# A change to a kernel

A Trainium2 kernel in raw Bass. Each change is traced through the code before it is run; then its result is given, and at the end why.

## The inputs

From the reference program:

~~~python
kernel_name = 'mk_prb_d1_jaxref_r8_5b982f'
~~~

The reference program's inputs, by name, type and shape:

~~~text
L0_attn_x: float32 [2, 512, 512]
L0_attn_wq_w: float32 [512, 512]
L0_attn_wq_b: float32 [512]
L0_attn_wk_w: float32 [16, 512]
L0_attn_wk_b: float32 [16]
L0_attn_wv_w: float32 [16, 512]
L0_attn_wv_b: float32 [16]
L0_attn_wo_w: float32 [512, 512]
L0_attn_wo_b: float32 [512]
L0_ffn_w_gate: float32 [8, 170, 64]
L0_ffn_w_up: float32 [8, 170, 64]
L0_ffn_w_down: float32 [8, 64, 170]
~~~

## The kernel

This version passes the check below. Parts that the changes do not touch are left out, as marked.

~~~python
import numpy as np
import concourse.bass as bass
from concourse import mybir
from contextlib import ExitStack
FP32 = mybir.dt.float32
BF16 = mybir.dt.bfloat16
FP16 = mybir.dt.float16
ALU = mybir.AluOpType
ACT = mybir.ActivationFunctionType
AX = mybir.AxisListType
P = 128
B, T, D = 2, 512, 512
TOK = B * T
NT = TOK // P
TT = T // P
DC = D // P
H, HD = 32, 16
VW = 2 * HD
J, OD, HID = 8, D // 8, 170
F = J * HID
MF = -(-F // P)
FL = F - (MF - 1) * P
GH = 4
NG = B * H // GH
GB = NG // B
GW = GH * T
NB = T // 32
PAIRS = [(0, 0), (0, 1), (0, 2), (1, 0), (1, 1), (2, 0)]
BANDS = len(PAIRS) * HD
ROWS = BANDS + 2
KV = BANDS + HD
QSLOTS = 2
Q_BANK = 2
TAIL = 5
SLOTS = 4
BLOCKS = [(kc, t) for kc in range(TT) for t in range(kc, TT)]
NBLK = len(BLOCKS)
WIDTH = [(TT - kc) * P for kc in range(TT)]
START = [GH * sum(WIDTH[:kc]) for kc in range(TT)]
PW = GH * sum(WIDTH)
DIAG = [s for s, (kc, t) in enumerate(BLOCKS) if kc == t]
QB = 32
NQ = T // QB
VISITS = [[(6, 0, 0), (0, 0, 14 * QB), (5, 1, 0), (1, 1, 12 * QB)], [(4, 0, 0), (2, 0, 10 * QB)], [(7, 0, 0), (3, 1, 0)]]
NV = len(VISITS)
VISIT_AT = {0: 0, 3: 1, 6: 2}
DOWN_BANK = 7
EARLY = 2
MDT_AT = {6: (0, 3), 7: (3, 6), 8: (6, 9), 9: (9, MF)}
ROWS_AT = {10 + 2 * (NV * g + v): (g, v) for g in range(EARLY) for v in range(NV)}
MAXIMA_EARLY = {17: 0}
BY_ACT = (2, 3)
BUILT = [0, DC, 2 * DC - len(BY_ACT), 3 * DC - 2 * len(BY_ACT)]
EXPANDED_AT = {2: (0, 0), 3: (0, 1), 4: (1, 0), 5: (1, 1)}
DOWN_EVEN = [{4: (0, 1), 5: (1, 2), 6: (2, 3), 8: (3, 4), 9: (4, 5)},
             {1: (5, 6), 2: (6, 7), 4: (7, 8), 5: (8, 9), 6: (9, 10), 7: (10, MF)}]
DOWN_ODD = [{0: (0, 1), 1: (1, 2), 2: (2, 3), 4: (3, 4), 5: (4, 5), 6: (5, 6), 8: (6, 7), 9: (7, 8)},
            {0: (8, 9), 1: (9, 10), 2: (10, MF)}]
DOWN_STEPS = 3 * NT // 2
DOWN_ADDED = {3 * j + a: (2 * j + b - 1, n) for j in range(NT // 2) for a, b, n in ((1, 1, 2), (3, 2, 0))}
MAXIMA_AT = 3
SUMS_AT = 3
SUMS_BANK = 6
OUT_BANK = 7
OUT_AT = {k: [(s, k - DOWN_STEPS, c) for c, s in enumerate((4, 6, 8)) if k - DOWN_STEPS < TT]
             + [(1, k - DOWN_STEPS - 1, DC - 1) for _ in range(k > DOWN_STEPS)] for k in range(DOWN_STEPS, NG + 1)}
LATE_AT = {NG - 2: [(4, 4, 0), (5, 4, 1), (6, 5, 0), (7, 5, 1), (8, 6, 0), (9, 6, 1)],
           NG - 1: [(0, 7, 0), (2, 7, 1)],
           NG: [(0, 4, 2), (2, 5, 2), (4, 6, 2), (5, 7, 2)]}
TILE_SETS = (slice(0, 2), slice(2, TT), slice(TT, NT))
LOADED = [0, 1, 2, 3, 4, 4, 5, 5]
KEEP_WARM = 5
EPS = 1e-5
WARM_UPS = 19
XS = 1024.0
HS = 0.125
MASKED = -1e30
def build(nc, x, wqT, wkvT, woT, bq, bkv, bo, wg, wu, wd, signs, bands, out):
    ctx = ExitStack()
    with ctx:
        def sb(name, shape, dt=FP32):
            return ctx.enter_context(nc.sbuf_tensor(name, shape, dt))
        def sem(name):
            return ctx.enter_context(nc.semaphore(name))
# ... lines 85 to 100 left out
        signs_sb = sb("signs_sb", [P, 2, DC, J])
        bands_sb = sb("bands_sb", [BANDS, 2])
        raw = sb("raw", [P, max(3 * F, SLOTS * GW // 2)])
        qstack = raw[0:ROWS, 0:SLOTS * GW // 2].bitcast(BF16)
        mgu = sb("mgu", [P, 2, DC, F], FP16)
        mg, mu = mgu[:, 0], mgu[:, 1]
# ... lines 107 to 115 left out
        kvf = early[0:KV, 2 * D:2 * D + TOK]
        kfirst = early[0:BANDS, TT * D:TT * D + TOK // 2].bitcast(BF16)
        krest = early[0:BANDS, TT * D + TOK // 2:TT * D + TOK // 2 + TOK]
        kcast = early[0:BANDS, TT * D + 3 * TOK // 2:TT * D + 2 * TOK].bitcast(BF16)
        kstack = sb("kstack", [ROWS, TOK], BF16)
        v_sb = sb("v_sb", [P, NT, VW])
# ... lines 122 to 141 left out
        identb = sb("identb", [P, P], BF16)
        pick = sb("pick", [P, QB], BF16)
        maskq = sb("maskq", [P, 2 * QB], BF16)
        negm = sb("negm", [P, 2, NQ])
        mparts = sb("mparts", [P, 2, 2, NQ], BF16)
        mrows = sb("mrows", [2 * NQ, 2, P], BF16)
        rden = sb("rden", [P, 2, NB])
        ps = ctx.enter_context(nc.psum_tensor("ps", [P, 8, 512], FP32))
        q_dram = nc.dram_tensor("q_parts", [3, D, TOK], BF16, kind="Internal").ap()
        m_dram = nc.dram_tensor("minus_maxima", [NG, GH, 2, T], BF16, kind="Internal").ap()
# ... lines 152 to 175 left out
        mrow_ld = [sem("mrow_ld0"), sem("mrow_ld1")]
        rows_ready, rows_used, m1_ready, mparts_ready = sem("rows_ready"), sem("rows_used"), sem("m1_ready"), sem("mparts_ready")
        mt_ready, mt_read, cols_ready, exp_ready = sem("mt_ready"), sem("mt_read"), sem("cols_ready"), sem("exp_ready")
        sel_ready, pv_ready, turned_ready, rden_ready, mean_ready, attnT_ready = (
# ... lines 180 to 183 left out
        def _(sp):
            x_t = x.rearrange("(n p) d -> p n d", p=P)
            def load_x(i):
                tiles = slice(LOADED.index(i), LOADED.index(i) + LOADED.count(i))
                sp.dma_start(x_sb[:, tiles, :], x_t[:, tiles, :]).then_inc(x_ld[i], 16)
            def load_raw(i, w):
                sp.dma_start(raw[:, i * F:(i + 1) * F], w).then_inc(raw_ld[i], 16)
            def store_high(u):
                b, m = u // DC, u % DC
                sp.wait_ge(q1_ready, u + 1)
                sp.dma_start(q_dram[0, m * P:(m + 1) * P, b * T:(b + 1) * T], qhigh[:, u, :]).then_inc(q_out[u], 16)
            def store_low(u):
                b, m = u // DC, u % DC
                sp.wait_ge(q2_ready, u + 1)
                sp.wait_ge(q3_ready, u + 1)
                sp.dma_start(q_dram[1:3, m * P:(m + 1) * P, b * T:(b + 1) * T].rearrange("r p t -> p r t"),
                             qlow[:, u % QSLOTS]).then_inc(q_out[u], 16)
# ... lines 201 to 213 left out
            def load_stack(g):
                sp.wait_ge(q_out[g // 2], 32)
                for r, (part, _) in enumerate(PAIRS):
                    sp.dma_start(
                        qstack[r * HD:(r + 1) * HD, (g % SLOTS) * GW:(g % SLOTS + 1) * GW].rearrange("d (h t) -> d h t", h=GH),
                        q_dram[part, (g % GB) * GH * HD:(g % GB + 1) * GH * HD, (g // GB) * T:(g // GB + 1) * T]
                        .rearrange("(h d) t -> d h t", d=HD)).then_inc(stack_ld[g % 2], 16)
            def load_maxima(g):
                sp.wait_ge(mt_read, g + 1)
                sp.dma_start(m_dram[g].rearrange("h r (s q) -> (r s) h q", q=QB),
                             mrows[:, g % 2, :].rearrange("s (h q) -> s h q", h=GH)).then_inc(mrow_st[g % 2], 16)
                sp.wait_ge(mrow_st[g % 2], 16 * (g // 2 + 1))
                sp.dma_start(qstack[BANDS:ROWS, (g % SLOTS) * GW:(g % SLOTS + 1) * GW].rearrange("r (h x) -> r h x", h=GH),
                             m_dram[g].rearrange("h r x -> r h x")).then_inc(mrow_ld[g % 2], 16)
            out_t = out.rearrange("(n p) d -> p n d", p=P)
            def store(t):
                sp.wait_ge(y_ready, t + 1)
                sp.dma_start(out_t[:, t, :], x_sb[:, t, :]).then_inc(y_out, 16)
# ... lines 232 to 238 left out
            store_low(2)
            sp.wait_ge(stack_ld[0], 16 * len(PAIRS))
            load_stack(2)
            store_low(3)
            sp.wait_ge(stack_ld[1], 16 * len(PAIRS))
            load_stack(3)
            for u in range(4, B * DC):
                store_low(u)
            load_maxima(0)
            for k in range(NG + 1):
                if SLOTS <= k + 3 < NG:
                    sp.wait_ge(cols_ready, NBLK * k)
                    load_stack(k + 3)
                if k + 1 < NG:
# ... lines 253 to 259 left out
        def _(pool):
# ... lines 261 to 265 left out
            pool.wait_ge(filled, 8)
            nc.gpsimd.memset(kstack[BANDS:ROWS, :], 1.0).then_inc(filled, 1)
            pool.wait_ge(filled, 9)
            for m in (identf, ident16, identb):
                nc.gpsimd.affine_select(out=m[:], in_=m[:], compare_op=ALU.not_equal, fill=1.0, base=0,
                                        pattern=[[-1, P]], channel_multiplier=1).then_inc(consts, 1)
            nc.gpsimd.affine_select(out=pick[:], in_=pick[:], compare_op=ALU.not_equal, fill=1.0, base=0,
                                    pattern=[[-1, QB]], channel_multiplier=1).then_inc(consts, 1)
            nc.gpsimd.affine_select(out=maskq[0:QB, :], in_=maskq[0:QB, :], compare_op=ALU.is_ge, fill=MASKED, base=0,
                                    pattern=[[-1, 2 * QB]], channel_multiplier=1).then_inc(consts, 1)
            def rsqrt(t):
                pool.wait_ge(vare_ready, t.stop)
                nc.gpsimd.tensor_tensor(rstd[:, t], vare[:, t], half[:, t], ALU.pow).then_inc(rstd_ready, t.stop - t.start)
            def q_third(u):
                pool.wait_ge(qr_ready, u + 1)
                pool.wait_ge(q2_ready, u + 1)
                nc.gpsimd.tensor_tensor(qlow[:, u % QSLOTS, 1, :], qrest[u], qlow[:, u % QSLOTS, 0, :],
                                        ALU.subtract).then_inc(q3_ready, 1)
            for t in TILE_SETS:
                rsqrt(t)
            pool.wait_ge(bo_ld, 16)
            def hidden_low(m, b, rows):
                n = 2 * m + b
                pool.wait_ge(hid_ready, n + 1)
                pool.wait_ge(hhi_ready, n + 1)
                cols = slice(b * T, (b + 1) * T)
                nc.gpsimd.tensor_tensor(hbuf[0:rows, 1, m, cols], hid[0:rows, b, :],
                                        hbuf[0:rows, 0, m, cols], ALU.subtract).then_inc(hlo_ready, 1)
            pool.wait_ge(xn_ready, NT)
            for m in range(MF):
# ... lines 296 to 304 left out
            def zero_above(g, s):
                kc = BLOCKS[s][0]
                corner = (probs[g % 2][:, START[kc]:START[kc] + GH * WIDTH[kc]]
                          .rearrange("p (h w) -> p h w", h=GH)[:, :, 0:P])
                pool.wait_ge(exp_ready, NBLK * g + s + 1)
                nc.gpsimd.affine_select(out=corner, in_=corner, compare_op=ALU.is_ge, fill=0.0, base=0,
                                        pattern=[[0, GH], [1, P]], channel_multiplier=-1).then_inc(sel_ready, 1)
            def divide(g):
                pool.wait_ge(rden_ready, g + 1)
                if g >= 4:
                    pool.wait_ge(attnT_ready, g // 2 - 1)
                src = turned[:, g % 2, :].rearrange("p (n r) -> p n r", n=NB)[:, :, 0:HD]
                dst = means[:, g // 2 % 2, :].rearrange("p (n r) -> p n r", n=NB)[:, :, g % 2 * HD:(g % 2 + 1) * HD]
                nc.gpsimd.tensor_tensor(dst, src, rden[:, g % 2, :].unsqueeze(2).to_broadcast([P, NB, HD]),
                                        ALU.mult).then_inc(mean_ready, 1)
# ... lines 320 to 329 left out
        def _(act):
# ... lines 331 to 337 left out
            def q_first(u):
                act.wait_ge(q_ready, u + 1)
                nc.scalar.activation(qhigh[:, u, :], ps[:, Q_BANK + u % DC, :], ACT.Identity,
                                     bias=bq_sb[:, u % DC:u % DC + 1]).then_inc(q1_ready, 1)
            def q_second(u):
                act.wait_ge(qr_ready, u + 1)
                if u >= QSLOTS:
                    act.wait_ge(q_out[u - QSLOTS], 32)
                nc.scalar.activation(qlow[:, u % QSLOTS, 0, :], qrest[u], ACT.Copy).then_inc(q2_ready, 1)
            def kv_full(b):
                act.wait_ge(k_ready, b + 1)
                nc.scalar.activation(kvf[:, b * T:(b + 1) * T], ps[0:KV, 6 + b, :], ACT.Identity,
                                     bias=bkv_sb[:, 0:1]).then_inc(kf_ready, 1)
            def k_first():
                act.wait_ge(kf_ready, B)
                nc.scalar.activation(kfirst, kvf[0:BANDS], ACT.Copy).then_inc(k1_ready, 1)
            def k_cast():
                act.wait_ge(kr_ready, 1)
                nc.scalar.activation(kcast, krest, ACT.Copy).then_inc(kc_ready, 1)
            def turned_x(n):
                act.wait_ge(xt_ready, n + 1)
                src = ps[:, n % 2, :].rearrange("p (c q) -> p c q", c=DC)
                nc.scalar.activation(xnT[:, :, n * P:(n + 1) * P], src, ACT.Copy).then_inc(xnT_ready, 1)
            def x_high(b):
                t = slice(b * T, (b + 1) * T)
                act.wait_ge(xnT_ready, (b + 1) * TT)
                for c in range(DC):
                    nc.scalar.activation(xhi[:, c, t], xnT[:, c, t], ACT.Copy, scale=XS).then_inc(xhi_ready, 1)
            def down_sum():
                act.wait_ge(raw_ld[2], 16)
                nc.scalar.activation(md[:, 0, :], raw[:, 2 * F:3 * F], ACT.Abs, accum_out=wsum[:, 2:3]).then_inc(wsum_act, 1)
            def expand(c, kind, dst, ks):
                for k in ks:
                    j = (2 * c) ^ k
                    last = nc.scalar.activation(dst[:, c, k * HID:(k + 1) * HID], tern[:, j * HID:(j + 1) * HID], ACT.Copy,
                                                scale=signs_sb[:, kind, c, k:k + 1])
                if ks[-1] == J - 1:
                    last.then_inc(built_act, 1)
            def expand_down(n):
                if n in EXPANDED_AT:
                    c, part = EXPANDED_AT[n]
                    act.wait_ge(tern_done, 3)
                    expand(BY_ACT[c], 1, md, range(part * J // 2, (part + 1) * J // 2))
# ... lines 381 to 397 left out
            for b in range(B):
                kv_full(b)
            def sigmoid(m, b, rows):
                n = 2 * m + b
                act.wait_ge(gate_ready, n + 1)
                nc.scalar.activation(sig[0:rows, b, :], ps[0:rows, 2 * b, :], ACT.Sigmoid,
                                     scale=gscale[0:rows, 0:1]).then_inc(sig_ready, 1)
            def hidden_high(m, b, rows):
                n = 2 * m + b
                cols = slice(b * T, (b + 1) * T)
                act.wait_ge(hid_ready, n + 1)
                nc.scalar.activation(hbuf[0:rows, 0, m, cols], hid[0:rows, b, :],
                                     ACT.Copy).then_inc(hhi_ready, 1)
# ... lines 411 to 419 left out
            def copy_down(m):
                rows = P if m < MF - 1 else FL
                act.wait_ge(mdt_ready, m + 1)
                nc.scalar.activation(mdT[0:rows, m, :], ps[0:rows, 4 + m % 4, 0:D // 2].bitcast(FP16),
                                     ACT.Copy).then_inc(mdT_ready[0], 1)
# ... lines 425 to 440 left out
            def exponent(g, s):
                kc, t = BLOCKS[s]
                dst = (probs[g % 2][:, START[kc]:START[kc] + GH * WIDTH[kc]]
                       .rearrange("p (h w) -> p h w", h=GH)[:, :, (t - kc) * P:(t - kc + 1) * P])
                act.wait_ge(cols_ready, NBLK * g + s + 1)
                if s == 0 and g >= 2:
                    act.wait_ge(pv_ready, g - 1)
                nc.scalar.activation(dst, ps[:, 4 + s % 2, :].rearrange("p (h q) -> p h q", h=GH), ACT.Exp,
                                     scale=float(HD) ** -0.5).then_inc(exp_ready, 1)
            act.wait_ge(built, BUILT[3])
            act.wait_ge(up_ready, 2 * MF)
# ... lines 452 to 455 left out
        def _(dve):
            def statistics(t):
                for n in range(t.start, t.stop):
                    dve.wait_ge(x_ld[LOADED[n]], 16)
                    nc.vector.bn_stats(stats[:, n, :], x_sb[:, n, :]).then_inc(stats_done, 1)
                for n in range(t.start, t.stop):
                    dve.wait_ge(stats_done, n + 1)
                    nc.vector.bn_aggr(mv[:, n, :], stats[:, n, :]).then_inc(mv_done, 1)
                dve.wait_ge(mv_done, t.stop)
                nc.vector.tensor_scalar(vare[:, t], mv[:, t, 1], EPS, None, ALU.add).then_inc(vare_ready, t.stop - t.start)
            def normalise(t):
                dve.wait_ge(rstd_ready, t.stop)
                for n in range(t.start, t.stop):
                    if n >= TT:
                        dve.wait_ge(xt_ready, n - TT + 1)
                    nc.vector.tensor_scalar(xn[:, n % TT, :], x_sb[:, n, :], mv[:, n, 0:1], rstd[:, n:n + 1],
                                            ALU.subtract, ALU.mult).then_inc(xn_ready, 1)
            def x_low(b):
                dve.wait_ge(xnT_ready, (b + 1) * TT)
                dve.wait_ge(xhi_ready, (b + 1) * DC)
                t = slice(b * T, (b + 1) * T)
                for c in range(DC):
                    last = nc.vector.scalar_tensor_tensor(out=xlo[:, c, t], in0=xnT[:, c, t], scalar=XS,
                                                          in1=xhi[:, c, t], op0=ALU.mult, op1=ALU.subtract)
                last.then_inc(xlo_ready, 1)
            def q_rest(u):
                dve.wait_ge(q1_ready, u + 1)
                nc.vector.scalar_tensor_tensor(out=qrest[u], in0=ps[:, Q_BANK + u % DC, :], scalar=bq_sb[:, u % DC:u % DC + 1],
                                               in1=qhigh[:, u, :], op0=ALU.add, op1=ALU.subtract).then_inc(qr_ready, 1)
            def k_rest():
                dve.wait_ge(k1_ready, 1)
                nc.vector.scalar_tensor_tensor(out=krest, in0=kfirst, scalar=bands_sb[:, 0:1], in1=kvf[0:BANDS],
                                               op0=ALU.mult, op1=ALU.add).then_inc(kr_ready, 1)
            def k_stack():
                dve.wait_ge(kc_ready, 1)
                nc.vector.scalar_tensor_tensor(out=kstack[0:BANDS, :], in0=kcast, scalar=bands_sb[:, 1:2], in1=krest,
                                               op0=ALU.mult, op1=ALU.add).then_inc(kstack_ready, 1)
            def v_copy(b):
                dve.wait_ge(v_ready, b + 1)
                nc.vector.tensor_copy(v_sb[:, b * TT:(b + 1) * TT, 0:HD],
                                      ps[:, 4, b * TT * HD:(b + 1) * TT * HD].rearrange("p (t d) -> p t d", t=TT)).then_inc(vsb_ready, 1)
            def negatives(w):
                if w:
                    dve.wait_ge(built, BUILT[w])
                if w == 2:
                    dve.wait_ge(built_act, len(BY_ACT))
                nc.vector.tensor_scalar(neg[:], raw[:, w * F:(w + 1) * F], nthr[:, w:w + 1], None,
                                        ALU.is_lt).then_inc(neg_done, 1)
            def ternary(w):
                dve.wait_ge(neg_done, w + 1)
                nc.vector.scalar_tensor_tensor(out=tern[:], in0=raw[:, w * F:(w + 1) * F], scalar=thr[:, w:w + 1], in1=neg[:],
                                               op0=ALU.is_gt, op1=ALU.subtract).then_inc(tern_done, 1)
                dve.wait_ge(tern_done, w + 1)
            def expand(c, kind, dst, ks=range(J)):
                for k in ks:
                    j = (2 * c) ^ k
                    last = nc.vector.tensor_scalar(dst[:, c, k * HID:(k + 1) * HID], tern[:, j * HID:(j + 1) * HID],
                                                   signs_sb[:, kind, c, k:k + 1], None, ALU.mult)
                if ks[-1] == J - 1:
                    last.then_inc(built, 1)
            nc.vector.memset(zeros, 0.0).then_inc(zeros_ready, 1)
            statistics(TILE_SETS[0])
# ... lines 518 to 520 left out
            def raw_sum(w):
                dve.wait_ge(raw_ld[w], 16)
                nc.vector.tensor_reduce(wsum[:, w:w + 1], raw[:, w * F:(w + 1) * F], axis=AX.X, op=ALU.add,
                                        apply_absolute_value=True).then_inc(wsum_ready, 1)
            def thresholds(w, bank, col):
                nc.vector.tensor_scalar(nthr[:, w], ps[:, bank, col], -0.5 / (2 * F * OD), None, ALU.mult).then_inc(thr_ready, 1)
                nc.vector.tensor_scalar(thr[:, w], ps[:, bank, col], 0.5 / (2 * F * OD), None, ALU.mult).then_inc(thr_ready, 1)
            def scales():
                nc.vector.tensor_scalar(gscale[:], thr[:, 0:1], 2.0 / XS, None, ALU.mult).then_inc(schain, 1)
                nc.vector.tensor_scalar(fprod[:], thr[:, 0:1], thr[:, 1:2], 8.0 / HS, ALU.mult, ALU.mult).then_inc(schain, 1)
                dve.wait_ge(schain, 2)
                nc.vector.tensor_scalar(fscale[:], fprod[:], thr[:, 2:3], None, ALU.mult).then_inc(scales_ready, 1)
# ... lines 533 to 564 left out
            q_rest(7)
            def hidden(m, b, rows, first=False):
                n = 2 * m + b
                dve.wait_ge(sig_ready, n + 1)
                nc.vector.scalar_tensor_tensor(out=gated[0:rows, b, :], in0=ps[0:rows, 2 * b, :], scalar=HS / (XS * XS),
                                               in1=sig[0:rows, b, :], op0=ALU.mult, op1=ALU.mult).then_inc(gated_ready, 1)
                dve.wait_ge(gated_ready, n + 1)
                dve.wait_ge(up_ready, n + 1)
                if not first:
                    dve.wait_ge(hlo_ready, n - 1)
                nc.vector.tensor_tensor(hid[0:rows, b, :], ps[0:rows, 2 * b + 1, :], gated[0:rows, b, :],
                                        ALU.mult).then_inc(hid_ready, 1)
            hidden(0, 0, P, first=True)
            k_rest()
            negatives(2)
            hidden(0, 1, P, first=True)
            ternary(2)
            def copy_down(m):
                dve.wait_ge(mdt_ready, m + 1)
                nc.vector.tensor_copy(mdT[:, m, :], ps[:, 4 + m % 4, 0:D // 2].bitcast(FP16)).then_inc(mdT_ready[1], 1)
            def add_down(tile):
                dve.wait_ge(down_ready, tile + 1)
                row = x_sb[:, tile, :]
                nc.vector.scalar_tensor_tensor(out=row, in0=ps[:, DOWN_BANK, :], scalar=fscale[:, 0:1], in1=row,
                                               op0=ALU.mult, op1=ALU.add).then_inc(down_used, 1)
            def add_output(t):
                dve.wait_ge(o_ready, t + 1)
                bank = OUT_BANK if t < TT else t - TT
                nc.vector.tensor_tensor(x_sb[:, t, :], ps[:, bank, :], x_sb[:, t, :], ALU.add).then_inc(y_ready, 1)
            def maxima(g, v):
                dve.wait_ge(rows_ready, NV * g + v + 1)
                for a, pair, col in VISITS[v]:
                    bank, keys = 4 * (g < EARLY) + 2 * pair, 2 * QB * (a + 1)
                    last = nc.vector.tensor_reduce(negm[:, g % 2, 2 * a:2 * a + 2], ps[:, bank:bank + 2, col:col + keys],
                                                   axis=AX.X, op=ALU.max, negate=True)
                last.then_inc(rows_used, 1)
            def split_maxima(g):
                dve.wait_ge(rows_used, NV * (g + 1))
                if g >= 2:
                    dve.wait_ge(mt_ready, g - 1)
                flat = negm[:, g % 2]
                nc.vector.tensor_copy(mparts[:, g % 2, 0, :], flat).then_inc(m1_ready, 1)
                dve.wait_ge(m1_ready, g + 1)
                nc.vector.tensor_tensor(mparts[:, g % 2, 1, :], flat, mparts[:, g % 2, 0, :],
                                        ALU.subtract).then_inc(mparts_ready, 1)
            def copy_maxima(g):
                dve.wait_ge(mt_ready, g + 1)
                if g >= 2:
                    dve.wait_ge(mrow_st[g % 2], 16 * (g // 2))
                nc.vector.tensor_copy(mrows[:, g % 2, :], ps[0:2 * NQ, 4 * (g + 1 < EARLY) + 3, 0:P // 2].bitcast(BF16)).then_inc(mt_read, 1)
            def turn_sums(g):
                dve.wait_ge(pv_ready, g + 1)
                if g >= 2:
                    dve.wait_ge(mean_ready, g - 1)
                nc.vector.transpose(turned[:, g % 2, :], ps[:, SUMS_BANK, :]).then_inc(turned_ready, 1)
                dve.wait_ge(turned_ready, g + 1)
                nc.vector.reciprocal(rden[:, g % 2, :],
                                     turned[:, g % 2, :].rearrange("p (n r) -> p n r", n=NB)[:, :, HD]).then_inc(rden_ready, 1)
            def turn_means(u):
                dve.wait_ge(mean_ready, 2 * u + 2)
                nc.vector.transpose(attnT[:, u % DC, u // DC * T:(u // DC + 1) * T], means[:, u % 2, :]).then_inc(attnT_ready, 1)
            for m in range(1, MF):
                for b in range(B):
                    hidden(m, b, P if m < MF - 1 else FL)
                    if B * m + b == 2:
                        for a in range(B):
                            v_copy(a)
                    if B * m + b == 3:
                        k_stack()
                    if B * m + b in EXPANDED_AT:
                        c, part = EXPANDED_AT[B * m + b]
                        expand(c, 1, md, range(part * J // 2, (part + 1) * J // 2))
                    for a in range(*MDT_AT.get(B * m + b, (0, 0))):
                        if a % 2:
                            copy_down(a)
                    if B * m + b in ROWS_AT:
                        g, n = ROWS_AT[B * m + b]
                        maxima(g, n)
                        if n == NV - 1:
                            split_maxima(g)
                    if B * m + b in MAXIMA_EARLY:
                        copy_maxima(MAXIMA_EARLY[B * m + b])
            dve.wait_ge(xb_ready, NT)
            dve.wait_ge(q_ready, B * DC)
            dve.wait_ge(k_ready, B)
            dve.wait_ge(xhi_ready, B * DC)
            for k in range(NG + 1):
                for v in range(NV):
                    if v == 1 and k + 1 < NG:
                        copy_maxima(k + 1)
                    if k + EARLY < NG:
                        maxima(k + EARLY, v)
                    if v == 2 and k + EARLY < NG:
                        split_maxima(k + EARLY)
                    if k in DOWN_ADDED and DOWN_ADDED[k][1] == v:
                        add_down(DOWN_ADDED[k][0])
                    if v == 0 and k > DOWN_STEPS:
                        add_output(k - DOWN_STEPS - 1)
                    if v == 1 and k:
                        turn_sums(k - 1)
                if k and k % 2 == 0:
                    turn_means(k // 2 - 1)
            for t in range(TT, NT):
                add_output(t)
        @block.tensor
        def _(pe):
            pe.wait_ge(zeros_ready, 1)
            for _ in range(WARM_UPS):
                nc.tensor.matmul(ps[:, 7, :], zeros[:, 0:P], zeros, start=True, stop=True)
            pe.wait_ge(consts, 5)
            def transposes(n):
                pe.wait_ge(xn_ready, n + 1)
                if n >= 2:
                    pe.wait_ge(xnT_ready, n - 1)
                for c in range(DC):
                    last = nc.tensor.transpose(ps[:, n % 2, c * P:(c + 1) * P], xn[:, n % TT, c * P:(c + 1) * P], identf[:])
                last.then_inc(xt_ready, 1)
            def project_q(u):
                b, m = u // DC, u % DC
                if b:
                    pe.wait_ge(q1_ready, m + 1)
                    pe.wait_ge(qr_ready, m + 1)
                for c in range(DC):
                    last = nc.tensor.matmul(ps[:, Q_BANK + m, :], wq_sb[:, c, m * P:(m + 1) * P], xnT[:, c, b * T:(b + 1) * T],
                                            start=c == 0, stop=c == DC - 1)
                last.then_inc(q_ready, 1)
            def project_kv(b):
                for c in range(DC):
                    last = nc.tensor.matmul(ps[0:KV, 6 + b, :], wkv_sb[:, c, :], xnT[:, c, b * T:(b + 1) * T],
                                            start=c == 0, stop=c == DC - 1)
                last.then_inc(k_ready, 1)
            def transpose_v(b):
                for i in range(TT):
                    at = b * TT + i
                    last = nc.tensor.transpose(ps[:, 4, at * HD:(at + 1) * HD], kvf[BANDS:KV, at * P:(at + 1) * P],
                                               identf[BANDS:KV, BANDS:KV])
                last.then_inc(v_ready, 1)
            def keep_warm():
                for _ in range(KEEP_WARM):
                    nc.tensor.matmul(ps[:, 7, :], zeros[:, 0:P], zeros, start=True, stop=True)
            for n in range(TT):
                transposes(n)
# ... lines 707 to 712 left out
            pe.wait_ge(wsum_ready, 2)
            nc.tensor.matmul(ps[:, 7, 0:2], ones[:], wsum[:, 0:2], start=True, stop=True).then_inc(total_ready, 1)
            project_q(2)
            for n in range(TT, NT):
# ... lines 717 to 720 left out
            pe.wait_ge(wsum_act, 1)
            nc.tensor.matmul(ps[:, 0, 0:1], ones[:], wsum[:, 2:3], start=True, stop=True).then_inc(total_ready, 1)
            for u in range(5, B * DC):
                project_q(u)
            pe.wait_ge(wkv_ld, 16)
            pe.wait_ge(thr_ready, 2)
            for b in range(B):
                project_kv(b)
            def hidden(m, b, rows, first=False):
                n = 2 * m + b
                t = slice(b * T, (b + 1) * T)
                if first:
                    pe.wait_ge(xlo_ready, b + 1)
                    if b:
                        pe.wait_ge(q1_ready, DC + 2)
                        pe.wait_ge(qr_ready, DC + 2)
                    else:
                        pe.wait_ge(thr_ready, 4)
                else:
                    pe.wait_ge(hid_ready, n - 1)
                for w, bank, ready in ((mg, 2 * b, gate_ready), (mu, 2 * b + 1, up_ready)):
                    if first:
                        pe.wait_ge(built, BUILT[bank % 2 + 1])
                        if bank % 2:
                            pe.wait_ge(built_act, len(BY_ACT))
                    for c in range(DC):
                        for h, xh in enumerate((xhi, xlo)):
                            last = nc.tensor.matmul(ps[0:rows, bank, :], w[:, c, m * P:m * P + rows], xh[:, c, t],
                                                    start=c == 0 and h == 0, stop=c == DC - 1 and h == 1)
                    last.then_inc(ready, 1)
            def transpose_down(m):
                rows = P if m < MF - 1 else FL
                if m == 0:
                    pe.wait_ge(built, BUILT[3])
                    pe.wait_ge(built_act, 2 * len(BY_ACT))
                    pe.wait_ge(q1_ready, B * DC)
                    pe.wait_ge(qr_ready, B * DC)
                    pe.wait_ge(kf_ready, B)
                    pe.wait_ge(vsb_ready, B)
                if m >= 4:
                    pe.wait_ge(mdT_ready[m % 2], (m - 4) // 2 + 1)
                for c in range(DC):
                    last = nc.tensor.transpose(ps[0:rows, 4 + m % 4, c * P // 2:(c + 1) * P // 2].bitcast(FP16),
                                               md[:, c, m * P:m * P + rows], ident16[:])
                last.then_inc(mdt_ready, 1)
            def down(tile, first, end):
                if first == 0 and tile:
                    pe.wait_ge(down_used, tile)
                elif first == 0:
                    pe.wait_ge(rows_used, NV * EARLY)
                    pe.wait_ge(hlo_ready, 2 * MF)
                    pe.wait_ge(hhi_ready, 2 * MF)
                for m in range(first, end):
                    rows = P if m < MF - 1 else FL
                    for h in range(2):
                        last = nc.tensor.matmul(ps[:, DOWN_BANK, :], hbuf[0:rows, h, m, tile * P:(tile + 1) * P], mdT[0:rows, m, :],
                                                start=m == 0 and h == 0, stop=m == MF - 1 and h == 1, skip_group_check=True)
                if end == MF:
                    last.then_inc(down_ready, 1)
            def scores_by_row(g, v):
                if g == 0 and v == 0:
                    pe.wait_ge(kstack_ready, 1)
                    pe.wait_ge(mdT_ready[0], -(-MF // 2))
                    pe.wait_ge(mdT_ready[1], MF // 2)
                if g == EARLY and v == 0:
                    pe.wait_ge(hid_ready, 2 * MF)
                if v == 0:
                    pe.wait_ge(stack_ld[g % 2], 16 * len(PAIRS) * (g // 2 + 1))
                if g or v:
                    pe.wait_ge(rows_used, NV * g + v)
                if g and v == NV - 1:
                    pe.wait_ge(mt_read, g)
                base = 4 * (g < EARLY)
                for a, pair, col in VISITS[v]:
                    end = col + 2 * QB * (a + 1)
                    for odd in range(2):
                        for h in range(GH):
                            nc.tensor.matmul(ps[h * QB:(h + 1) * QB, base + 2 * pair + odd, end - (2 - odd) * QB:end], pick[:],
                                             maskq[:, 0:(2 - odd) * QB], start=col == 0, stop=False, skip_group_check=True)
                for a, pair, col in VISITS[v]:
                    for odd in range(2):
                        keys = QB * (2 * a + odd + 1)
                        for h in range(GH):
                            at_q = (g % SLOTS) * GW + h * T + keys - QB
                            last = nc.tensor.matmul(ps[h * QB:(h + 1) * QB, base + 2 * pair + odd, col:col + keys], qstack[0:BANDS, at_q:at_q + QB],
                                                    kstack[0:BANDS, (g // GB) * T:(g // GB) * T + keys],
                                                    start=False, stop=True, skip_group_check=True)
                last.then_inc(rows_ready, 1)
            def turn_maxima(g):
                pe.wait_ge(mparts_ready, g + 1)
                pe.wait_ge(rows_used, min(NV * (g + 1) + 1, NV * NG))
                if g:
                    pe.wait_ge(mt_read, g)
                nc.tensor.transpose(ps[0:2 * NQ, 4 * (g + 1 < EARLY) + 3, 0:P // 2].bitcast(BF16),
                                    mparts[:, g % 2].rearrange("p a s -> p (a s)"), identb[:]).then_inc(mt_ready, 1)
            def scores_by_column(g, s):
                kc, t = BLOCKS[s]
                if g == 0 and s == 0:
                    pe.wait_ge(rows_used, NV * EARLY)
                if s == 0:
                    pe.wait_ge(mrow_ld[g % 2], 16 * (g // 2 + 1))
                if g or s >= 2:
                    pe.wait_ge(exp_ready, NBLK * g + s - 1)
                at_k = (g // GB) * T + kc * P
                qs = qstack[:, (g % SLOTS) * GW:(g % SLOTS + 1) * GW].rearrange("r (h q) -> r h q", h=GH)
                nc.tensor.matmul(ps[:, 4 + s % 2, :].rearrange("p (h q) -> p h q", h=GH), kstack[:, at_k:at_k + P],
                                 qs[:, :, t * P:(t + 1) * P], start=True, stop=True).then_inc(cols_ready, 1)
            def weighted_sums(g):
                pe.wait_ge(exp_ready, NBLK * (g + 1))
                pe.wait_ge(sel_ready, len(DIAG) * (g + 1))
                if g:
                    pe.wait_ge(turned_ready, g)
                for kc in range(TT):
                    for h in range(GH):
                        at = START[kc] + h * WIDTH[kc]
                        last = nc.tensor.matmul(ps[h * VW:(h + 1) * VW, SUMS_BANK, kc * P:T], v_sb[:, g // GB * TT + kc, :],
                                                probs[g % 2][:, at:at + WIDTH[kc]], start=kc == 0, stop=kc == TT - 1,
                                                skip_group_check=True)
                last.then_inc(pv_ready, 1)
            def project_out(t, c):
                bank = OUT_BANK if t < TT else t - TT
                if c == 0:
                    pe.wait_ge(wo_ld, 16)
                    if t == 0:
                        pe.wait_ge(down_used, NT)
                    elif t < TT:
                        pe.wait_ge(y_ready, t)
                    elif t == TT:
                        pe.wait_ge(rows_used, NV * NG)
                        pe.wait_ge(mt_read, NG)
                pe.wait_ge(attnT_ready, t // TT * DC + c + 1)
                last = nc.tensor.matmul(ps[:, bank, :], attnT[:, c, t * P:(t + 1) * P], wo_sb[:, c, :],
                                        start=c == 0, stop=c == DC - 1, skip_group_check=True)
                if c == DC - 1:
                    last.then_inc(o_ready, 1)
            for b in range(B):
                hidden(0, b, P, first=True)
            pe.wait_ge(kf_ready, B)
            pe.wait_ge(q1_ready, DC + 3)
            pe.wait_ge(qr_ready, DC + 3)
            for b in range(B):
                transpose_v(b)
            for m in range(1, MF):
                for b in range(B):
                    hidden(m, b, P if m < MF - 1 else FL)
                    for a in range(*MDT_AT.get(B * m + b, (0, 0))):
                        transpose_down(a)
                    if B * m + b in ROWS_AT:
                        scores_by_row(*ROWS_AT[B * m + b])
                    if B * m + b in MAXIMA_EARLY:
                        turn_maxima(MAXIMA_EARLY[B * m + b])
            for k in range(NG + 1):
                for s in range(NBLK):
                    if k < NG:
                        scores_by_column(k, s)
                    if k + 1 < NG and s == MAXIMA_AT:
                        turn_maxima(k + 1)
                    if k + EARLY < NG and s in VISIT_AT:
                        scores_by_row(k + EARLY, VISIT_AT[s])
                    if k and s == SUMS_AT:
                        weighted_sums(k - 1)
                    j, phase = k // 3, k % 3
                    if j < NT // 2 and phase < 2 and s in DOWN_EVEN[phase]:
                        down(2 * j, *DOWN_EVEN[phase][s])
                    if j < NT // 2 and phase == 2 and s in DOWN_ODD[0]:
                        down(2 * j + 1, *DOWN_ODD[0][s])
                    if 0 < j <= NT // 2 and phase == 0 and s in DOWN_ODD[1]:
                        down(2 * j - 1, *DOWN_ODD[1][s])
                    for at, t, c in OUT_AT.get(k, []) + LATE_AT.get(k, []):
                        if at == s:
                            project_out(t, c)
            for t in range(TT, NT):
                project_out(t, DC - 1)
def octonion_signs():
    s = np.zeros((J, J, J), np.float32)
    s[0, 0, 0] = 1.0
    for i in range(1, J):
        s[0, i, i] = s[i, 0, i] = 1.0
        s[i, i, 0] = -1.0
    for a, b, c in [(1, 2, 3), (1, 4, 5), (1, 7, 6), (2, 4, 6), (2, 5, 7), (3, 4, 7), (3, 6, 5)]:
        for p, q, r in ((a, b, c), (b, c, a), (c, a, b)):
            s[p, q, r], s[q, p, r] = 1.0, -1.0
    return s
def slots(w, component_last):
    w = w.transpose(0, 2, 1) if component_last else w
    halves = [w[[j ^ h for j in range(J)]].transpose(1, 0, 2).reshape(OD, F) for h in range(2)]
    return np.ascontiguousarray(np.concatenate(halves, 0))
def kernel(**inputs):
# ... lines 909 to 913 left out
    for c in range(DC):
        for h in range(2):
            for k in range(J):
                rows = slice(h * OD, (h + 1) * OD)
                i = 2 * c + h
                signs[rows, 0, c, k] = s[i ^ k, i, k]
                signs[rows, 1, c, k] = s[i ^ k, k, i]
    bands = np.zeros((BANDS, 2), np.float32)
    for r, (_, part) in enumerate(PAIRS):
        bands[r * HD:(r + 1) * HD, 0:part] = -1.0
    arrays = {
        "x": a["attn_x"].reshape(TOK, D),
        "wqT": a["attn_wq_w"].T,
        "wkvT": np.concatenate([a["attn_wk_w"].T] * len(PAIRS) + [a["attn_wv_w"].T], 1),
        "woT": a["attn_wo_w"].T.reshape(DC, 2, GH, HD, D).transpose(0, 2, 1, 3, 4).reshape(D, D),
        "bq": a["attn_wq_b"].reshape(DC, P).T,
        "bkv": np.concatenate([a["attn_wk_b"]] * len(PAIRS) + [a["attn_wv_b"]]).reshape(KV, 1),
        "bo": a["attn_wo_b"],
        "wg": slots(a["ffn_w_gate"], True),
# ... lines 933 to 939 left out
    args = [nc.dram_tensor(k, v.shape, mybir.dt.from_np(v.dtype), kind="ExternalInput").ap() for k, v in arrays.items()]
    out = nc.dram_tensor("out", (TOK, D), FP32, kind="ExternalOutput").ap()
# ... lines 942 to 945 left out
~~~

## The check

Each version is built for the chip and then run in the instruction-level simulator with its race detector on. The run must end, and the outputs must be finite and agree with the reference within bounds. A version can fail by a data race, a semaphore race, a deadlock, NaN or inf, wrong values, a read of memory that it has not written, or a refusal by the build. The simulator fills memory that was never written with NaN and refuses most reads of bytes that still belong to an earlier tile.

## Change 1, to the kernel above

~~~diff
--- before.py
+++ after.py
@@ -41,13 +41,16 @@
 DIAG = [s for s, (kc, t) in enumerate(BLOCKS) if kc == t]
 QB = 32
 NQ = T // QB
-VISITS = [[(6, 0, 0), (0, 0, 14 * QB), (5, 1, 0), (1, 1, 12 * QB)], [(4, 0, 0), (2, 0, 10 * QB)], [(7, 0, 0), (3, 1, 0)]]
-NV = len(VISITS)
+UNITS = [(0, ((3, 0), (2, 8 * QB))), (0, ((4, 0), (1, 10 * QB))), (2, ((6, 0), (0, 14 * QB))), (0, ((7, 0),)), (2, ((5, 0),))]
+NU = len(UNITS)
+FREE = [-1, 1, 0, 2, 3]
+VISITS = [(0,), (1, 2), (3, 4)]
+TURN_BANKS = [7] + [4] * (NG - 1)
 VISIT_AT = {0: 0, 3: 1, 6: 2}
 DOWN_BANK = 7
 EARLY = 2
 MDT_AT = {6: (0, 3), 7: (3, 6), 8: (6, 9), 9: (9, MF)}
-ROWS_AT = {10 + 2 * (NV * g + v): (g, v) for g in range(EARLY) for v in range(NV)}
+ROWS_AT = {10 + 2 * (len(VISITS) * g + v): (g, v) for g in range(EARLY) for v in range(len(VISITS))}
 MAXIMA_EARLY = {17: 0}
 BY_ACT = (2, 3)
 BUILT = [0, DC, 2 * DC - len(BY_ACT), 3 * DC - 2 * len(BY_ACT)]
@@ -591,15 +594,17 @@
                 dve.wait_ge(o_ready, t + 1)
                 bank = OUT_BANK if t < TT else t - TT
                 nc.vector.tensor_tensor(x_sb[:, t, :], ps[:, bank, :], x_sb[:, t, :], ALU.add).then_inc(y_ready, 1)
-            def maxima(g, v):
-                dve.wait_ge(rows_ready, NV * g + v + 1)
-                for a, pair, col in VISITS[v]:
-                    bank, keys = 4 * (g < EARLY) + 2 * pair, 2 * QB * (a + 1)
+            def maxima(g, n):
+                dve.wait_ge(rows_ready, NU * g + n + 1)
+                first, blocks = UNITS[n]
+                bank = 4 * (g < EARLY) + first
+                for a, col in blocks:
+                    keys = 2 * QB * (a + 1)
                     last = nc.vector.tensor_reduce(negm[:, g % 2, 2 * a:2 * a + 2], ps[:, bank:bank + 2, col:col + keys],
                                                    axis=AX.X, op=ALU.max, negate=True)
                 last.then_inc(rows_used, 1)
             def split_maxima(g):
-                dve.wait_ge(rows_used, NV * (g + 1))
+                dve.wait_ge(rows_used, NU * (g + 1))
                 if g >= 2:
                     dve.wait_ge(mt_ready, g - 1)
                 flat = negm[:, g % 2]
@@ -611,7 +616,7 @@
                 dve.wait_ge(mt_ready, g + 1)
                 if g >= 2:
                     dve.wait_ge(mrow_st[g % 2], 16 * (g // 2))
-                nc.vector.tensor_copy(mrows[:, g % 2, :], ps[0:2 * NQ, 4 * (g + 1 < EARLY) + 3, 0:P // 2].bitcast(BF16)).then_inc(mt_read, 1)
+                nc.vector.tensor_copy(mrows[:, g % 2, :], ps[0:2 * NQ, TURN_BANKS[g], 0:P // 2].bitcast(BF16)).then_inc(mt_read, 1)
             def turn_sums(g):
                 dve.wait_ge(pv_ready, g + 1)
                 if g >= 2:
@@ -638,9 +643,10 @@
                         if a % 2:
                             copy_down(a)
                     if B * m + b in ROWS_AT:
-                        g, n = ROWS_AT[B * m + b]
-                        maxima(g, n)
-                        if n == NV - 1:
+                        g, v = ROWS_AT[B * m + b]
+                        for n in VISITS[v]:
+                            maxima(g, n)
+                        if v == len(VISITS) - 1:
                             split_maxima(g)
                     if B * m + b in MAXIMA_EARLY:
                         copy_maxima(MAXIMA_EARLY[B * m + b])
@@ -649,19 +655,27 @@
             dve.wait_ge(k_ready, B)
             dve.wait_ge(xhi_ready, B * DC)
             for k in range(NG + 1):
-                for v in range(NV):
-                    if v == 1 and k + 1 < NG:
-                        copy_maxima(k + 1)
-                    if k + EARLY < NG:
-                        maxima(k + EARLY, v)
-                    if v == 2 and k + EARLY < NG:
-                        split_maxima(k + EARLY)
-                    if k in DOWN_ADDED and DOWN_ADDED[k][1] == v:
-                        add_down(DOWN_ADDED[k][0])
-                    if v == 0 and k > DOWN_STEPS:
-                        add_output(k - DOWN_STEPS - 1)
-                    if v == 1 and k:
-                        turn_sums(k - 1)
+                rows, down_added = k + EARLY < NG, DOWN_ADDED.get(k)
+                if rows:
+                    maxima(k + EARLY, 0)
+                if down_added and down_added[1] == 0:
+                    add_down(down_added[0])
+                if k > DOWN_STEPS:
+                    add_output(k - DOWN_STEPS - 1)
+                if k + 1 < NG:
+                    copy_maxima(k + 1)
+                if rows:
+                    maxima(k + EARLY, 1)
+                    maxima(k + EARLY, 2)
+                if k:
+                    turn_sums(k - 1)
+                if rows:
+                    maxima(k + EARLY, 3)
+                    maxima(k + EARLY, 4)
+                if down_added and down_added[1]:
+                    add_down(down_added[0])
+                if rows:
+                    split_maxima(k + EARLY)
                 if k and k % 2 == 0:
                     turn_means(k // 2 - 1)
             for t in range(TT, NT):
@@ -767,7 +781,7 @@
                 if first == 0 and tile:
                     pe.wait_ge(down_used, tile)
                 elif first == 0:
-                    pe.wait_ge(rows_used, NV * EARLY)
+                    pe.wait_ge(rows_used, NU * EARLY)
                     pe.wait_ge(hlo_ready, 2 * MF)
                     pe.wait_ge(hhi_ready, 2 * MF)
                 for m in range(first, end):
@@ -777,50 +791,54 @@
                                                 start=m == 0 and h == 0, stop=m == MF - 1 and h == 1, skip_group_check=True)
                 if end == MF:
                     last.then_inc(down_ready, 1)
-            def scores_by_row(g, v):
-                if g == 0 and v == 0:
+            def scores_by_row(g, n):
+                if g == 0 and n == 0:
                     pe.wait_ge(kstack_ready, 1)
                     pe.wait_ge(mdT_ready[0], -(-MF // 2))
                     pe.wait_ge(mdT_ready[1], MF // 2)
-                if g == EARLY and v == 0:
+                if g == EARLY and n == 0:
                     pe.wait_ge(hid_ready, 2 * MF)
-                if v == 0:
+                if n == 0:
                     pe.wait_ge(stack_ld[g % 2], 16 * len(PAIRS) * (g // 2 + 1))
-                if g or v:
-                    pe.wait_ge(rows_used, NV * g + v)
-                if g and v == NV - 1:
-                    pe.wait_ge(mt_read, g)
-                base = 4 * (g < EARLY)
-                for a, pair, col in VISITS[v]:
+                if NU * g + FREE[n] > 0:
+                    pe.wait_ge(rows_used, NU * g + FREE[n])
+                if g == 1 and n == 2:
+                    pe.wait_ge(mt_read, 1)
+                first, blocks = UNITS[n]
+                bank = 4 * (g < EARLY) + first
+                for a, col in blocks:
                     end = col + 2 * QB * (a + 1)
                     for odd in range(2):
                         for h in range(GH):
-                            nc.tensor.matmul(ps[h * QB:(h + 1) * QB, base + 2 * pair + odd, end - (2 - odd) * QB:end], pick[:],
+                            nc.tensor.matmul(ps[h * QB:(h + 1) * QB, bank + odd, end - (2 - odd) * QB:end], pick[:],
                                              maskq[:, 0:(2 - odd) * QB], start=col == 0, stop=False, skip_group_check=True)
-                for a, pair, col in VISITS[v]:
+                for a, col in blocks:
                     for odd in range(2):
                         keys = QB * (2 * a + odd + 1)
                         for h in range(GH):
                             at_q = (g % SLOTS) * GW + h * T + keys - QB
-                            last = nc.tensor.matmul(ps[h * QB:(h + 1) * QB, base + 2 * pair + odd, col:col + keys], qstack[0:BANDS, at_q:at_q + QB],
+                            last = nc.tensor.matmul(ps[h * QB:(h + 1) * QB, bank + odd, col:col + keys], qstack[0:BANDS, at_q:at_q + QB],
                                                     kstack[0:BANDS, (g // GB) * T:(g // GB) * T + keys],
                                                     start=False, stop=True, skip_group_check=True)
                 last.then_inc(rows_ready, 1)
             def turn_maxima(g):
                 pe.wait_ge(mparts_ready, g + 1)
-                pe.wait_ge(rows_used, min(NV * (g + 1) + 1, NV * NG))
                 if g:
-                    pe.wait_ge(mt_read, g)
-                nc.tensor.transpose(ps[0:2 * NQ, 4 * (g + 1 < EARLY) + 3, 0:P // 2].bitcast(BF16),
+                    pe.wait_ge(exp_ready, NBLK * (g - 1) + MAXIMA_AT)
+                else:
+                    pe.wait_ge(rows_used, NU)
+                nc.tensor.transpose(ps[0:2 * NQ, TURN_BANKS[g], 0:P // 2].bitcast(BF16),
                                     mparts[:, g % 2].rearrange("p a s -> p (a s)"), identb[:]).then_inc(mt_ready, 1)
             def scores_by_column(g, s):
                 kc, t = BLOCKS[s]
                 if g == 0 and s == 0:
-                    pe.wait_ge(rows_used, NV * EARLY)
+                    pe.wait_ge(rows_used, NU * EARLY)
                 if s == 0:
                     pe.wait_ge(mrow_ld[g % 2], 16 * (g // 2 + 1))
                 if g or s >= 2:
                     pe.wait_ge(exp_ready, NBLK * g + s - 1)
+                if s == MAXIMA_AT + 1 and g + 1 < NG:
+                    pe.wait_ge(mt_read, g + 2)
                 at_k = (g // GB) * T + kc * P
                 qs = qstack[:, (g % SLOTS) * GW:(g % SLOTS + 1) * GW].rearrange("r (h q) -> r h q", h=GH)
                 nc.tensor.matmul(ps[:, 4 + s % 2, :].rearrange("p (h q) -> p h q", h=GH), kstack[:, at_k:at_k + P],
@@ -846,7 +864,7 @@
                     elif t < TT:
                         pe.wait_ge(y_ready, t)
                     elif t == TT:
-                        pe.wait_ge(rows_used, NV * NG)
+                        pe.wait_ge(rows_used, NU * NG)
                         pe.wait_ge(mt_read, NG)
                 pe.wait_ge(attnT_ready, t // TT * DC + c + 1)
                 last = nc.tensor.matmul(ps[:, bank, :], attnT[:, c, t * P:(t + 1) * P], wo_sb[:, c, :],
@@ -866,17 +884,20 @@
                     for a in range(*MDT_AT.get(B * m + b, (0, 0))):
                         transpose_down(a)
                     if B * m + b in ROWS_AT:
-                        scores_by_row(*ROWS_AT[B * m + b])
+                        g, v = ROWS_AT[B * m + b]
+                        for n in VISITS[v]:
+                            scores_by_row(g, n)
                     if B * m + b in MAXIMA_EARLY:
                         turn_maxima(MAXIMA_EARLY[B * m + b])
             for k in range(NG + 1):
                 for s in range(NBLK):
                     if k < NG:
                         scores_by_column(k, s)
+                    if k + EARLY < NG and s in VISIT_AT:
+                        for n in VISITS[VISIT_AT[s]]:
+                            scores_by_row(k + EARLY, n)
                     if k + 1 < NG and s == MAXIMA_AT:
                         turn_maxima(k + 1)
-                    if k + EARLY < NG and s in VISIT_AT:
-                        scores_by_row(k + EARLY, VISIT_AT[s])
                     if k and s == SUMS_AT:
                         weighted_sums(k - 1)
                     j, phase = k // 3, k % 3
~~~

### Trace

1. Hunks in order.
 - Constants: `VISITS` becomes `UNITS` (five units, each one bank pair with its `(a, col)` blocks), with `NU`, `FREE`, a new `VISITS` of unit numbers, and `TURN_BANKS`; `ROWS_AT` uses `len(VISITS)`; `NV` goes.
 - DVE `maxima`, `split_maxima`: `rows_ready` and `rows_used` counted per unit.
 - `copy_maxima`: PSUM bank from `TURN_BANKS`.
 - DVE early loop: units per visit.
 - DVE main loop: unrolled and reordered.
 - PE `down`: threshold `NU * EARLY`.
 - PE `scores_by_row`, `turn_maxima`, `scores_by_column`: new waits and banks.
 - `project_out`: threshold `NU * NG`.
 - PE loops: units per visit; at s=3 the rows precede `turn_maxima`.

2. Constants: NG = 16, NBLK = 10, MF = 11, NU = 5, DOWN_STEPS = 12. `TURN_BANKS` has 1 + 15 = 16 entries, bank 7 for g=0 and bank 4 for the rest. Extents are 64(a+1). Unit 0: a=3 on 0..256, a=2 on 256..448. Unit 1: a=4 on 0..320, a=1 on 320..448. Unit 2: a=6 on 0..448, a=0 on 448..512. Unit 3: a=7 on 0..512. Unit 4: a=5 on 0..384. No overlap, at most 512 columns, and all eight values of a occur once, so `negm` is filled completely.

3. Can one block's `start` destroy another's mask? `start=col == 0` clears the bits of the bank and quadrant, as the Trainium skill's PSUM page states. In unit 0 the a=3 masks come first (columns 192..256 in the even bank, 224..256 in the odd one). The a=2 mask then writes 384..448 (even) with the bits clear, so it overwrites. Only afterwards do scores run with `start=False`: they add on masked columns and overwrite elsewhere. For a=2 even, keys = 160 gives 256..416, and 416..448 keeps the full mask. Every unit has its col 0 block first, so stale bits from the preceding unit are cleared each time. The values hold.

4. Is a bank pair free when a unit writes it? The wait is `rows_used >= NU * g + FREE[n]`. Unit 0 needs 5g-1: unit 3 of g-1 read, the last user of pair 0. Unit 1 needs 5g+1: unit 0 read. Unit 2 needs 5g: unit 4 of g-1 read. Unit 3 needs 5g+2: unit 1 read. Unit 4 needs 5g+3: unit 2 read. All five match their pairs.
 For g=0, units 0 and 2 have no such wait (values -1 and 0). Banks 4..7 were last read by the mdT copies, and unit 0 waits `mdT_ready[0] >= 6` and `mdT_ready[1] >= 5`. For g=2 the base becomes 0. Banks 0..3 were read by sigmoid, gated and hid; `hid_ready >= 22` covers them, since hid waits on gated and gated on sigmoid.

5. Early turn. At 17, `turn_maxima(0)` waits `mparts_ready >= 1` and `rows_used >= 5`, so bank 7 has been read by unit 4 of g=0. At 16 only unit 0 of g=1 ran, banks 4 and 5. At 18, unit 1 uses 4 and 5, then unit 2 uses 6 and 7. Could unit 2 overwrite the transpose in bank 7? `if g == 1 and n == 2: pe.wait_ge(mt_read, 1)` prevents it, and DVE runs `copy_maxima(0)` at 17, ahead of the maxima of 18. Down into bank 7 begins at k=0, s=4, later on PE and after `rows_used >= 10`.

6. Bank 4 in the main loop. Columns use bank `4 + s % 2`. At k=0: s=0 and s=2 write bank 4, s=1 and s=3 bank 5. `turn_maxima(1)` comes after s=3 and waits `exp_ready >= 3`, so the ACT read of s=2 has ended. The next PE writer of bank 4 is s=4; does it wait for the DVE read? `s == MAXIMA_AT + 1` gives `mt_read >= 2`, reached by `copy_maxima(1)`. At k=7: `exp_ready >= 73`, then `mt_read >= 9`. At k=14: `exp_ready >= 143`, `mt_read >= 16`. At k=15 there is neither turn nor wait. ACT in that window reads bank 5, the sums use bank 6, rows use banks 0..3, down or output bank 7. The dropped `mt_read >= g` in `turn_maxima` is implied by the s=4 wait of the previous k; for g=1 the prior turn used bank 7.

7. Does the earlier `mt_read` wait close a cycle? At k, PE s=4 needs DVE `copy_maxima(k+1)`. Ahead of it on DVE stand `maxima(k+2, 0)`, fed by PE at s=0; possibly `add_down` with phase 0, whose down ends at s=2 (`DOWN_ODD[1]`); and `add_output(k-13)`, fed by `project_out(k-13, 3)` at s=1. `copy_maxima` needs `turn_maxima(k+1)` at s=3. Before that on PE stand unit 1 (needs `maxima(k+2, 0)`) and unit 2 (needs units of g=k+1, read in DVE's k-1). The turn needs `split_maxima(k+1)`, in DVE's k-1 as well. Its `mrow_st` wait is on the store of g-2, issued by SP two iterations back. All sources precede s=4.
 The remaining risk is the DVE tail of k-1: `turn_means` waits for Pool's `divide(k-2)`. Where Pool places it is in lines left out; `rden_ready` for it comes in DVE's k-1, so a placement within that Pool iteration closes. The printed lines show no cycle.

8. Rest of the DVE iteration. `maxima` 1 and 2 need units issued at s=3. `turn_sums(k-1)` needs `weighted_sums(k-1)`, also s=3, before the s=4 wait. PE s=6 units 3 and 4 need maxima 1 and 2, both before DVE's wait for them. At k=1, `add_down(0)` waits for down finishing at s=7; `split_maxima(3)` follows it and is needed only at k=2, s=3. Down of tile 1 starts at k=2 and needs `down_used >= 1`: met. Unit 0 at k=2 needs `rows_used >= 19`, unit 3 of g=3, which precedes `add_down(0)`. No cycle there.

9. Reuse of `negm[:, g % 2]`: unit 0 of g is issued at k=g-2, after `turn_maxima(g-2)` waited for `mparts_ready`; `maxima(g, 0)` waits on that unit, so the earlier reads are ordered. RAW in `split_maxima` is covered by `rows_used >= 5(g+1)`. `mparts` reuse keeps its `mt_ready` wait. `qstack`: unit 0 waits `stack_ld`, and SP's `cols_ready` wait trails all row reads of that slot.

10. Output tail. At k=14, s=4, `project_out(4, 0)` writes bank 0 after `rows_used >= 80` and `mt_read >= 16`. The g=15 maxima run in DVE's k=13, so both thresholds are reachable. At k=12, tile 7's `add_down` runs early and `down_used >= 8` is met for bank 7. `NV` no longer occurs in any printed line; unseen lines are stated untouched.

11. Operands: `ps[:, bank:bank + 2, ...]` reaches at most banks 6..7, and the transpose output keeps its shape and dtype at bank 4. Nothing new for the build to refuse.

12. Weighing: every bank handover has a matching wait with exact counts, and the deadlock chain closes on printed lines apart from the unseen Pool order. The riskiest new access is the maxima transpose in bank 4 between columns s=2 and s=4; `exp_ready >= NBLK * (g - 1) + MAXIMA_AT` and `mt_read >= g + 2` at s=4 close it. The forecast is a pass.

Verdict before the run: it passes the check (chance of passing: 90 in 100).

### Result

The version passed the check. It also gave the right result on a Trainium2 chip.

## Why change 1 passed

A near version failed with a data race:

~~~text
PsumBankConflict: PSUM bank conflict (core 0): PE WRITE(ps) and the earlier DVE READ(ps) both use PSUM bank 5, partitions 0-31, and nothing orders them: the earlier instruction is DVE instruction #181 and engine PE is only synchronized with DVE instructions through #178.
Prior Instruction I-1512 : DVE TensorCopy wait:S[mt_ready]>=1 out=[dt.bfloat16@mrows_set:[[256, 32], [1, 128]]] in=[dt.bfloat16@ps_set+6016:[[8192, 32], [1, 128]]]  update:S[mt_read]++1
[cut]
~~~

From that version to this one:

~~~diff
--- before.py
+++ after.py
@@ -46,5 +46,5 @@
 FREE = [-1, 1, 0, 2, 3]
 VISITS = [(0,), (1, 2), (3, 4)]
-TURN_BANK, TURN_COL = 1, T - P // 2
+TURN_BANKS = [7] + [4] * (NG - 1)
 VISIT_AT = {0: 0, 3: 1, 6: 2}
 DOWN_BANK = 7
@@ -617,5 +617,5 @@
                 if g >= 2:
                     dve.wait_ge(mrow_st[g % 2], 16 * (g // 2))
-                nc.vector.tensor_copy(mrows[:, g % 2, :], ps[0:2 * NQ, 4 * (g + 1 < EARLY) + TURN_BANK, TURN_COL:T].bitcast(BF16)).then_inc(mt_read, 1)
+                nc.vector.tensor_copy(mrows[:, g % 2, :], ps[0:2 * NQ, TURN_BANKS[g], 0:P // 2].bitcast(BF16)).then_inc(mt_read, 1)
             def turn_sums(g):
                 dve.wait_ge(pv_ready, g + 1)
@@ -803,6 +803,6 @@
                 if NU * g + FREE[n] > 0:
                     pe.wait_ge(rows_used, NU * g + FREE[n])
-                if g and n == 3:
-                    pe.wait_ge(mt_read, g)
+                if g == 1 and n == 2:
+                    pe.wait_ge(mt_read, 1)
                 first, blocks = UNITS[n]
                 bank = 4 * (g < EARLY) + first
@@ -824,8 +824,9 @@
             def turn_maxima(g):
                 pe.wait_ge(mparts_ready, g + 1)
-                pe.wait_ge(rows_used, min(NU * (g + 1) + 1, NU * NG))
                 if g:
-                    pe.wait_ge(mt_read, g)
-                nc.tensor.transpose(ps[0:2 * NQ, 4 * (g + 1 < EARLY) + TURN_BANK, TURN_COL:T].bitcast(BF16),
+                    pe.wait_ge(exp_ready, NBLK * (g - 1) + MAXIMA_AT)
+                else:
+                    pe.wait_ge(rows_used, NU)
+                nc.tensor.transpose(ps[0:2 * NQ, TURN_BANKS[g], 0:P // 2].bitcast(BF16),
                                     mparts[:, g % 2].rearrange("p a s -> p (a s)"), identb[:]).then_inc(mt_ready, 1)
             def scores_by_column(g, s):
@@ -837,4 +838,6 @@
                 if g or s >= 2:
                     pe.wait_ge(exp_ready, NBLK * g + s - 1)
+                if s == MAXIMA_AT + 1 and g + 1 < NG:
+                    pe.wait_ge(mt_read, g + 2)
                 at_k = (g // GB) * T + kc * P
                 qs = qstack[:, (g % SLOTS) * GW:(g % SLOTS + 1) * GW].rearrange("r (h q) -> r h q", h=GH)
~~~

PE's next write into the bank DVE is still copying is the easiest place to break. Under `TURN_BANKS`, transpose 0 uses bank 7. `if g == 1 and n == 2: pe.wait_ge(mt_read, 1)` stops unit 2 of g=1 (banks 6 and 7) until DVE's copy ends. Later transposes use bank 4 after `exp_ready` reaches 10(g-1)+3. At s=4 `pe.wait_ge(mt_read, g + 2)` holds the next column write there.

In the near version transpose 0 lay in bank 5, columns 448 to 511. The message shows this: offset 6016 in bf16 elements is byte 12032, which is 5*2048 + 448*4. Among the row units, the `mt_read` wait stood only at n == 3. Unit 1 of g=1 writes banks 4 and 5 after `rows_used` >= 6, an event DVE signals before `copy_maxima(0)`. PE was therefore unordered with DVE #181. The message does not name the PE instruction; unit 1 is the likely one.

Disjoint columns do not help. The rule comes from the message and the Trainium skill's PSUM page: two engines on one bank and quadrant must be ordered, whatever the columns. That the near version collides on a chip is not run.

The trace in hindsight. The forecast was right. Steps 5 and 6 decided it: bank 7 is held by `mt_read` >= 1 at unit 2 of g=1, and bank 4 by `exp_ready` 3, 73, 143 and `mt_read` 2, 9, 16 for k = 0, 7, 14. Step 4's `FREE` thresholds recount correctly against the bank pairs. Step 7 rested on Pool's unseen placement of `divide` and on SP's left-out calls of `load_maxima`; the pass settles that they close no cycle.

To carry over. When a PSUM scratch tile moves to another bank, find the next write to that whole bank by the other engine and check that its wait counts the scratch reader's completion, because disjoint columns and an earlier reader's semaphore do not order the two.
